# A change to a kernel

A Trainium2 kernel in Tile for eight cores. Each change is traced through the code before it is run; then its result is given, and at the end why.

## The inputs

From the reference program:

~~~python
kernel_name = 'mk_xattn_ffn_d1_seqx_r2_4c7ecb'
~~~

The reference program's inputs, by name, type and shape, before any split over the cores:

~~~text
x: bfloat16 [16, 512, 512]
ctx_1024: bfloat16 [16, 77, 512]
L0_xattn_w_sim: bfloat16 [1536]
L0_xattn_b_sim: bfloat16 [1]
L0_xattn_W_qv: bfloat16 [2048, 512]
L0_xattn_b_qv: bfloat16 [512]
L0_ffn_W1: bfloat16 [512, 2048]
L0_ffn_b1: bfloat16 [2048]
L0_ffn_quantum_phases: bfloat16 [2048]
L0_ffn_quantum_weights_real: bfloat16 [2048]
L0_ffn_quantum_weights_imag: bfloat16 [2048]
L0_ffn_W2: bfloat16 [2048, 512]
L0_ffn_b2: bfloat16 [512]
~~~

## The kernel

This version passes the check below. Parts that the changes do not touch are left out, as marked.

~~~python
import math
import concourse.tile as tile
from concourse import bass, mybir
from concourse.libnrt import (
    PhysicalAddress,
    get_dma_mask_from_physical,
    logical_to_physical_core_id,
)
from concourse.masks import make_identity
BF = mybir.dt.bfloat16
F32 = mybir.dt.float32
I32 = mybir.dt.int32
I16 = mybir.dt.int16
ALU = mybir.AluOpType
ACTF = mybir.ActivationFunctionType
AX = mybir.AxisListType
NB = 2
S = 512
D = 512
J = 77
F = 2048
T = 4
K = 4
# ... lines 24 to 26 left out
UNIT = TURN / (2.0 * math.pi)
RAD = (2.0 * math.pi / TURN) * (1.0 - 3e-7)
# ... lines 29 to 31 left out
def kernel(tc, ins, outs):
# ... lines 33 to 45 left out
    const = es.enter_context(tc.tile_pool(name="const", bufs=1))
    wk = es.enter_context(tc.tile_pool(name="wk", bufs=2))
    ff = es.enter_context(tc.tile_pool(name="ff", bufs=3))
    ps_h = es.enter_context(tc.tile_pool(name="ps_h", bufs=4, space=bass.MemoryType.PSUM))
    ps_a = es.enter_context(tc.tile_pool(name="ps_a", bufs=3, space=bass.MemoryType.PSUM))
    ps_t = es.enter_context(tc.tile_pool(name="ps_t", bufs=1, space=bass.MemoryType.PSUM))
# ... lines 52 to 55 left out
    def landing(i, rank, c0, c1):
        if i < T:
            return landD[i][rank, :, c0:c1]
        return landS[:, i - T, rank - 1, c0:c1]
    with es, tc.collective(
        replica_groups=[list(range(8))], shared_outs=[a[:] for a in landD] + [landS[:]], sems=len(groups)
    ) as cc:
        xs = [const.tile([128, T, D], BF, name=f"xs{b}") for b in range(NB)]
        hq = [const.tile([J, D], BF, name=f"hq{b}") for b in range(NB)]
        wq = const.tile([128, 4, K, D], BF, name="wq")
        w1 = const.tile([128, K, F], BF, name="w1")
        w2 = const.tile([128, M, D], BF, name="w2")
        prm = const.tile([64, 128], BF, name="prm")
        wsr = const.tile([12, 128], BF, name="wsr")
        b2t = const.tile([128, D], BF, name="b2t")
        hqWs = [const.tile([J + 1, D], BF, name=f"hqW{b}") for b in range(NB)]
        ATs = [const.tile([J + 1, S], BF, name=f"AT{b}") for b in range(NB)]
# ... lines 73 to 79 stand in the diff
                )
        wqv = W_qv.rearrange("(g k p) n -> p g k n", g=4, p=128)
        nc.sync.dma_start(out=wq[:, 1], in_=wqv[:, 1])
        nc.sync.dma_start(out=hq[1][:], in_=ctx[1])
        for b in range(NB):
            nc.sync.dma_start(out=hqWs[b][J : J + 1, :], in_=b_qv[:].unsqueeze(0))
        nc.sync.dma_start(out=wq[:, 2], in_=wqv[:, 2])
        nc.sync.dma_start(out=xs[1][:], in_=xv[1])
        for g in (3, 0):
            nc.sync.dma_start(out=wq[:, g], in_=wqv[:, g])
        for i, v in enumerate((th, wr, wi, b1)):
            nc.sync.dma_start(
                out=prm[16 * i : 16 * i + 16, :],
# ... lines 93 to 106 left out
        ident = const.tile([128, 128], BF, name="ident")
# ... lines 108 to 110 left out
        epsT = const.tile([128, 1], F32, name="epsT")
        nc.vector.memset(epsT[:], EPS)
        nc.scalar.preload_act_table_set("natural_log_exp_and_others")
        mhalf = const.tile([128, T], F32, name="mhalf")
# ... lines 115 to 117 left out
        def warm(n):
            wp = ps_h.tile([128, S], F32, name="wp", tag="h")
            for i in range(n):
                nc.tensor.matmul(
                    wp[:], lhsT=ones[:, 0:128], rhs=ones[:], start=True, stop=True
                )
# ... lines 124 to 144 stand in the diff
                ph[:, 0], thT, UNIT, 0.0, op0=ALU.mult, op1=ALU.add
            )
            nc.gpsimd.tensor_scalar(
                ph[:, 1], thT, UNIT, TURN / 4, op0=ALU.mult, op1=ALU.add
            )
            ph16 = phs[:].bitcast(I16)[:, 0 : 4 * M : 2]
            phf = const.tile([128, M], F32, name="phf")
# ... lines 152 to 154 left out
        def ffn_gain():
            wrT, wiT = prmT[:, M : 2 * M], prmT[:, 2 * M : 3 * M]
            ph16 = phs[:].bitcast(I16)[:, 0 : 4 * M : 2]
            nc.scalar.activation(sc[:], ph16, ACTF.Sin, scale=RAD)
            g2 = const.tile([128, M], F32, name="g2")
            nc.gpsimd.tensor_mul(gg[:], sc[:, M : 2 * M], wrT)
            nc.gpsimd.tensor_mul(g2[:], sc[:, 0:M], wiT)
            nc.gpsimd.tensor_add(gg[:], gg[:], g2[:])
            nc.gpsimd.tensor_mul(gg[:], gg[:], wiT)
            nc.gpsimd.tensor_scalar_mul(gg[:], gg[:], 0.1)
        def rstd(mv, rs, a, b):
            ve = wk.tile([128, T], F32, name="ve")
            nc.gpsimd.tensor_scalar_add(ve[:, a:b], mv[:, a:b, 1], EPS)
            nc.gpsimd.tensor_tensor(
# ... lines 169 to 175 stand in the diff
            sts = [bstat(src(t)) for t in ts]
            for t, st_ in zip(ts, sts):
                nc.vector.bn_aggr(mv[:, t, :], st_[:])
        def evac(eng, dst, src):
            if eng is nc.scalar:
# ... lines 181 to 198 stand in the diff
            for n, shape, dt in (
                ("mv", [128, T, 2], F32),
                ("rs", [128, T], F32),
                ("hqT", [128, K, J], BF),
                ("G", [128, K, J], BF),
                ("srow", [1, T, J], BF),
                ("nmx", [128, T], F32),
                ("ex", [128, T, J], BF),
                ("rsum", [128, T], F32),
                ("An", [128, T, J], BF),
                ("e", [128, T], BF),
                ("ngm", [128, 1], F32),
                ("hcs", [128, K], F32),
                ("x1", [128, T, D], F32),
                ("mv2", [128, T, 2], F32),
                ("rs2", [128, T], F32),
            ):
                q[n] = const.tile(shape, dt, name=f"{n}{b}")
            scr = const.tile([128, M, S], BF, name=f"scr{b}")
            q["scr"] = scr
            q["xn"] = scr[:, 0:4, :]
# ... lines 220 to 252 stand in the diff
        alv = const.tile([128, 1], F32, name="alv")
        def a_sum(b, t):
            junk = wk.tile([128, D], BF, name="junk")
            nc.scalar.activation(
                junk[:], xs[b][:, t, :], ACTF.Identity, accum_out=asum[:]
            )
        def a_mean():
            nc.scalar.mul(amean[:], asum[:], -1.0 / D)
        def a_ssq(b, t):
            junk = wk.tile([128, D], BF, name="junk")
            nc.scalar.activation(
                junk[:], xs[b][:, t, :], ACTF.Square, bias=amean[:], accum_out=assq[:]
            )
        def a_rstd(b, t):
            nc.scalar.activation(alv[:], assq[:], ACTF.Ln, scale=1.0 / D, bias=epsT[:])
            nc.scalar.activation(
                st[b]["rs"][:, t : t + 1], alv[:], ACTF.Exp, scale=-0.5
            )
        def a_apply(b, t):
            nc.vector.tensor_scalar(
                st[b]["xn"][:, t, :],
                xs[b][:, t, :],
                amean[:],
                st[b]["rs"][:, t : t + 1],
                op0=ALU.add,
                op1=ALU.mult,
            )
        def tok_apply(b, t):
            mv, rs, xn = (st[b][n] for n in ("mv", "rs", "xn"))
            nc.vector.tensor_scalar(
                xn[:, t, :],
                xs[b][:, t, :],
                mv[:, t, 0:1],
                rs[:, t : t + 1],
# ... lines 287 to 328 stand in the diff
                    lhsT=w2c[:, k : k + 1],
                    rhs=hqT[:, k, :],
                    start=(k == 0),
                    stop=(k == K - 1),
                )
            st[b]["sp"] = sp
        def ctx_rowev(b):
# ... lines 336 to 346 stand in the diff
                    rhs=wq[:, 1, k, :],
# ... lines 348 to 360 stand in the diff
            )
            for i in range(2):
                t = 2 * h + i
                for k in range(K):
                    nc.tensor.matmul(
                        sim[:, i, 0:J],
                        lhsT=xnT[:, k, t * 128 : (t + 1) * 128],
                        rhs=G[:, k, :],
                        start=False,
# ... lines 370 to 378 stand in the diff
                nmx[:, 2 * h : 2 * h + 2],
                sim[:, :, 0:J],
                axis=AX.X,
                op=ALU.max,
                negate=True,
            )
        def smax_exp(b, h):
            sim, nmx, ex, rsum = (st[b][n] for n in (f"sim{h}", "nmx", "ex", "rsum"))
            for i in range(2):
                t = 2 * h + i
                nc.scalar.activation(
                    ex[:, t, :],
                    sim[:, i, 0:J],
                    ACTF.Exp,
                    bias=nmx[:, t : t + 1],
                    accum_out=rsum[:, t : t + 1],
                )
        def gmax(b):
# ... lines 397 to 420 stand in the diff
            )
        def sim_t(t, pool, tag):
            G, srow, xnT = (st[0][n] for n in ("G", "srow", "xnT"))
            sim = pool.tile([128, 128], F32, name="simt", tag=tag)
            nc.tensor.matmul(
                sim[:, 0:J], lhsT=ones[0:1, 0:128], rhs=srow[:, 0, :],
                start=True, stop=False,
            )
            for k in range(K):
                nc.tensor.matmul(
                    sim[:, 0:J],
                    lhsT=xnT[:, k, t * 128 : (t + 1) * 128],
                    rhs=G[:, k, :],
# ... lines 434 to 437 left out
        def max_t(t):
            nc.vector.tensor_reduce(
                st[0]["nmx"][:, t : t + 1],
                st[0][f"simt{t}"][:, 0:J],
                axis=AX.X,
                op=ALU.max,
                negate=True,
            )
        def exp_t(t):
            nc.scalar.activation(
                st[0]["ex"][:, t, :],
                st[0][f"simt{t}"][:, 0:J],
                ACTF.Exp,
                bias=st[0]["nmx"][:, t : t + 1],
                accum_out=st[0]["rsum"][:, t : t + 1],
            )
        def rec_t(t):
            rinv = wk.tile([128, 1], F32, name="rinvt", bufs=4)
            nc.vector.reciprocal(rinv[:], st[0]["rsum"][:, t : t + 1])
            st[0][f"rinvt{t}"] = rinv
        def an_t(t):
# ... lines 459 to 472 stand in the diff
                    lhsT=hq[0][:, k * 128 : (k + 1) * 128],
                    rhs=ATs[0][0:J, t * 128 : (t + 1) * 128],
                    start=True,
                    stop=True,
# ... lines 477 to 483 stand in the diff
            cs = slice(t * 128, (t + 1) * 128)
            nc.vector.tensor_mul(
                st[0]["z"][:, :, cs], st[0]["xnT"][:, :, cs], st[0][f"qpt{t}"][:]
            )
        def arecip(b, h):
            rinv = wk.tile([128, 2], F32, name="rinv", bufs=4)
            nc.vector.reciprocal(rinv[:], st[b]["rsum"][:, 2 * h : 2 * h + 2])
            st[b][f"rinv{h}"] = rinv
        def anorm(b, h):
            ts = slice(2 * h, 2 * h + 2)
            rinv = st[b][f"rinv{h}"]
            nc.vector.tensor_tensor(
                st[b]["An"][:, ts, :],
                st[b]["ex"][:, ts, :],
# ... lines 498 to 516 stand in the diff
                        hc[:, k : k + 1],
                        lhsT=xn[:, t, k * 128 : (k + 1) * 128],
                        rhs=e[:, t : t + 1],
                        start=(t == 0),
                        stop=(t == T - 1),
                    )
            for t in range(T):
                nc.tensor.matmul(
                    hc[:, 4:5],
                    lhsT=ones[:, 0:128],
                    rhs=e[:, t : t + 1],
# ... lines 528 to 533 stand in the diff
        def wprep(b, k, pool=False):
            Wp, hcs = st[b]["Wp"], st[b]["hcs"]
            w4 = wk.tile([128, D], BF, name="w4", bufs=4)
            if pool:
                nc.gpsimd.tensor_scalar(
                    w4[:], wq[:, 3, k, :], hcs[:, k : k + 1], 1.0,
                    op0=ALU.mult, op1=ALU.mult,
                )
            else:
                nc.scalar.activation(
                    w4[:], wq[:, 3, k, :], ACTF.Identity, scale=hcs[:, k : k + 1]
                )
            st[b][f"w4{k}"] = w4
        def wadd(b, k, eng=nc.vector):
# ... lines 548 to 555 stand in the diff
                lhsT=hq[b][:, k * 128 : (k + 1) * 128],
                rhs=ATs[b][0:J, :],
# ... lines 558 to 568 stand in the diff
            )
        def mix_head(b, t, pool=ps_a, tag="acc"):
            acc = pool.tile([128, D], F32, name="acc", tag=tag)
            ts = slice(t * 128, (t + 1) * 128)
            nc.tensor.matmul(
                acc[:], lhsT=ATs[b][:, ts], rhs=hqWs[b][:], start=True, stop=False
            )
            st[b][f"acc{t}"] = acc
        def mix_body(b, t, ks=range(K)):
            z, acc = st[b]["z"], st[b][f"acc{t}"]
            ts = slice(t * 128, (t + 1) * 128)
            for k in ks:
                nc.tensor.matmul(
                    acc[:], lhsT=z[:, k, ts], rhs=wq[:, 2, k, :],
                    start=False, stop=False,
                )
# ... lines 585 to 591 stand in the diff
                nc.tensor.matmul(
                    qp[:, i, :],
                    lhsT=hq[b][:, k * 128 : (k + 1) * 128],
                    rhs=ATs[b][0:J, h * 256 : (h + 1) * 256],
# ... lines 596 to 606 stand in the diff
                st[b]["z"][:, ks, cs], st[b]["xnT"][:, ks, cs], st[b][f"qph{h}{p}"][:]
            )
        def mix_w(b, t):
            xnT, Wp, acc = st[b]["xnT"], st[b]["Wp"], st[b][f"acc{t}"]
            ts = slice(t * 128, (t + 1) * 128)
            for k in range(K):
                nc.tensor.matmul(
                    acc[:], lhsT=xnT[:, k, ts], rhs=Wp[:, k, :],
                    start=False, stop=(k == K - 1),
                )
        def resid(b, t):
            x1 = st[b]["x1"]
            nc.vector.tensor_add(x1[:, t, :], st[b][f"acc{t}"][:], xs[b][:, t, :])
# ... lines 620 to 627 left out
        sq2 = const.tile([128, T], F32, name="sq2")
        nmrs = [const.tile([128, T], F32, name=f"nmr{b}") for b in range(NB)]
        def resid0(t):
            nc.vector.scalar_tensor_tensor(
                st[0]["x1"][:, t, :],
                st[0][f"acc{t}"][:],
                1.0,
                xs[0][:, t, :],
                op0=ALU.mult,
                op1=ALU.add,
                accum_out=sm2[:, t : t + 1],
            )
        def mean0(t):
            nc.scalar.mul(nm2[:, t : t + 1], sm2[:, t : t + 1], -1.0 / D)
        def ssq0(t):
            junk = wk.tile([128, D], BF, name="junk")
            nc.scalar.activation(
                junk[:],
                st[0]["x1"][:, t, :],
                ACTF.Square,
# ... lines 648 to 660 stand in the diff
            if b:
                mean = st[b]["mv2"][:, a:e, 0]
                nc.gpsimd.tensor_mul(nmr, mean, rs2)
                nc.gpsimd.tensor_scalar(
                    nmr, nmr, -1.0, 1.0, op0=ALU.mult, op1=ALU.mult
                )
            else:
                nc.gpsimd.tensor_mul(nmr, nm2[:, a:e], rs2)
        def n2_apply(b, t):
            xn2 = wk.tile([128, D], BF, name="xn2", bufs=4)
            nc.gpsimd.tensor_scalar(
                xn2[:],
                st[b]["x1"][:, t, :],
                st[b]["rs2"][:, t : t + 1],
                nmrs[b][:, t : t + 1],
                op0=ALU.mult,
                op1=ALU.add,
            )
            st[b][f"xn2{t}"] = xn2
        def n2_applyv(t):
            xn2 = wk.tile([128, D], BF, name="xn2", bufs=4)
            nc.vector.tensor_scalar(
                xn2[:],
                st[0]["x1"][:, t, :],
                nm2[:, t : t + 1],
                st[0]["rs2"][:, t : t + 1],
                op0=ALU.add,
# ... lines 688 to 695 stand in the diff
                nc.gpsimd.tensor_add(x1[:, t, :], x1[:, t, :], b2t[:])
        acts = [const.tile([128, M, S], BF, name="act0"), st[0]["scr"]]
        pend = []
        def f1_sin(q):
# ... lines 700 to 702 left out
            nc.scalar.activation(
                sn[:].rearrange("p n w -> p (n w)"),
                yi[:].rearrange("p n w -> p (n w)").bitcast(I16)[:, 0 : 2 * S : 2],
                ACTF.Sin,
                scale=RAD,
# ... lines 708 to 742 left out
        def ffn1(b, m0, m1, c0=0, c1=S):
            xn2T = st[b]["xn2T"]
            w = c1 - c0
            n = S // w
            for m in range(m0, m1, n):
# ... lines 748 to 758 left out
                for i in range(n):
                    nc.scalar.activation(
# ... lines 761 to 763 left out
                        scale=0.1 * UNIT,
                        bias=phb[:, m + i : m + i + 1],
# ... lines 766 to 772 left out
        def ffn2(b, t, parts=1):
            x1 = st[b]["x1"]
            w = D // parts
            for c in range(0, D, w):
                acc = ps_a.tile([128, w], F32, name="acc2", tag="acc")
# ... lines 778 to 787 left out
                nc.vector.tensor_add(
                    ys[:, b * T + t, c : c + w], acc[:], x1[:, t, c : c + w]
# ... lines 790 to 795 left out
            for _ in range(n):
                next(g)
# ... lines 798 to 978 stand in the diff
            mix_w(1, 0)
            resid(1, 0)
            ffn1(0, 3, 4)
            mix_w(1, 1)
# ... lines 983 to 985 left out
            mix_z(1, 3)
            rstats(1, 1)
            n2_rstd(1, 0, 2)
            n2_apply(1, 0)
            n2_apply(1, 1)
            ffn1(0, 5, 6)
            mix_w(1, 2)
            resid(1, 2)
            ffn1(0, 6, 7)
            mix_w(1, 3)
# ... lines 996 to 1000 left out
            n2_apply(1, 2)
            n2_apply(1, 3)
            add_b2(0)
            add_b2(1)
# ... lines 1005 to 1013 stand in the diff
            f = chain(*(ffn2(0, t) for t in range(T)), ffn2(1, 0), ffn2(1, 1))
            for p in range(8):
# ... lines 1016 to 1031 left out
        ):
            rank = arm.logical % 8
            if rank == 0:
# ... lines 1035 to 1045 left out
                for g, (i, c0, c1) in enumerate(groups):
# ... lines 1047 to 1050 left out
                    else:
                        src = landS[:, i - T, :, c0:c1]
                        cc.wait_inc(cc.sems[g], inc, acquire=[src])
# ... lines 1054 to 1072 left out
~~~

## The check

Each version is built for the chip and then run in the instruction-level simulator with its race detector on. The run must end, and the outputs must be finite and agree with the reference within bounds. A version can fail by a data race, a semaphore race, a deadlock, NaN or inf, wrong values, a read of memory that it has not written, or a refusal by the build. The simulator fills memory that was never written with NaN and refuses most reads of bytes that still belong to an earlier tile. Tile gives a tile its slot at its first write; tiles of one tag take their slots in the order in which the code first writes them, while other ready work may be reordered; a deadlock over slots is found when the kernel is built.

## Change 1, to the kernel above

~~~diff
--- before.py
+++ after.py
@@ -73,7 +73,7 @@
         xv = [x[b].rearrange("(t p) d -> p t d", p=128) for b in range(NB)]
         for t in range(T):
             nc.sync.dma_start(out=xs[0][:, t, :], in_=xv[0][:, t, :])
-            if t == 0:
+            if t == 1:
                 nc.sync.dma_start(out=hq[0][:], in_=ctx[0])
                 nc.sync.dma_start(
                     out=wsr[:], in_=w_sim.rearrange("(m p) -> m p", p=128)
@@ -124,21 +124,24 @@
         warm(6)
         wcol = const.tile([128, 12], F32, name="wcol")
         w2c = const.tile([128, K], BF, name="w2c")
-        def sim_params():
-            pw = ps_a.tile([128, 12], BF, name="pw", tag="acc")
-            nc.tensor.transpose(pw[:], wsr[:], ident[:12, :12])
-            nc.scalar.copy(wcol[:], pw[:])
-            nc.scalar.copy(w2c[:], pw[:, 4:8])
+        pre = {}
+        def pw_pe(pool, tag):
+            pre["pw"] = pool.tile([128, 12], BF, name="pw", tag=tag)
+            nc.tensor.transpose(pre["pw"][:], wsr[:], ident[:12, :12])
+        def pw_ev():
+            nc.scalar.copy(wcol[:], pre["pw"][:])
+            nc.scalar.copy(w2c[:], pre["pw"][:, 4:8])
         prmT = const.tile([128, 64], F32, name="prmT")
         phb = const.tile([128, M], F32, name="phb")
         gg = const.tile([128, M], F32, name="gg")
         b1T = prmT[:, 48:64]
         sc = const.tile([128, 2 * M], F32, name="sc")
         phs = const.tile([128, 2 * M], I32, name="phs")
-        def ffn_params():
-            pp = ps_t.tile([128, 64], BF, name="pp", tag="tp")
-            nc.tensor.transpose(pp[:], prm[:], ident[:64, :64])
-            nc.scalar.copy(prmT[:], pp[:])
+        def pp_pe(pool, tag):
+            pre["pp"] = pool.tile([128, 64], BF, name="pp", tag=tag)
+            nc.tensor.transpose(pre["pp"][:], prm[:], ident[:64, :64])
+        def pp_ev():
+            nc.scalar.copy(prmT[:], pre["pp"][:])
             thT = prmT[:, 0:M]
             ph = phs[:].rearrange("p (a m) -> p a m", a=2)
             nc.gpsimd.tensor_scalar(
@@ -169,7 +172,7 @@
                 rs[:, a:b], ve[:, a:b], mhalf[:, a:b], op=ALU.pow
             )
         def bstat(src):
-            st_ = wk.tile([128, 6], F32, name="st_", bufs=4)
+            st_ = wk.tile([128, 6], F32, name="st_", bufs=8)
             nc.vector.bn_stats(st_[:], src)
             return st_
         def stats(mv, ts, src):
@@ -181,18 +184,15 @@
                 nc.scalar.copy(dst, src)
             else:
                 eng.tensor_copy(dst, src)
-        def transpose_in(src, dst, t, eng, alt=False):
-            evac_in(dst, t, eng, transpose_pe(src, alt))
-        def evac_in(dst, t, eng, tp):
-            evac(eng, dst[:, :, t * 128 : (t + 1) * 128], tp[:])
-        def transpose_pe(src, alt):
-            pool, tag = {False: (ps_t, "tp"), True: (ps_h, "h"), "a": (ps_a, "acc")}[alt]
+        def transpose_pe(src, pool, tag):
             tp = pool.tile([128, K, 128], BF, name="tp", tag=tag)
             for k in range(K):
                 nc.tensor.transpose(
                     tp[:, k, :], src[:, k * 128 : (k + 1) * 128], ident[:]
                 )
             return tp
+        def transpose_ev(dst, t, eng, tp):
+            evac(eng, dst[:, :, t * 128 : (t + 1) * 128], tp[:])
         st = [dict() for _ in range(NB)]
         for b in range(NB):
             q = st[b]
@@ -220,33 +220,20 @@
             q["xnT"] = scr[:, 4:8, :]
             q["Wp"] = scr[:, 8:12, :]
             q["z"] = q["xn2T"] = scr[:, 12:16, :]
-        def tok_stats(b, ts):
-            stats(st[b]["mv"], ts, lambda t: xs[b][:, t, :])
-        def g_act(k):
-            nc.scalar.activation(
-                st[0]["G"][:, k, :],
-                st[0]["hqT"][:, k, :],
-                ACTF.Identity,
-                scale=wcol[:, 8 + k : 9 + k],
-                bias=wcol[:, k : k + 1],
-            )
-        def ag(t):
-            nc.vector.bn_aggr(st[0]["mv"][:, t, :], st[0][f"bs{t}"][:])
-        def bs(t):
-            st[0][f"bs{t}"] = bstat(xs[0][:, t, :])
+        def bs(b, t):
+            st[b][f"bs{t}"] = bstat(xs[b][:, t, :])
+        def ag(b, t):
+            nc.vector.bn_aggr(st[b]["mv"][:, t, :], st[b][f"bs{t}"][:])
         def tok_ln(b, a, e):
             lv = wk.tile([128, T], F32, name="lvt", bufs=4)
             nc.scalar.activation(
                 lv[:, a:e], st[b]["mv"][:, a:e, 1], ACTF.Ln, bias=epsT[:]
             )
-            st[b]["lv"] = lv
+            st[b][f"lv{a}"] = lv
         def tok_exp(b, a, e):
             nc.scalar.activation(
-                st[b]["rs"][:, a:e], st[b]["lv"][:, a:e], ACTF.Exp, scale=-0.5
-            )
-        def tok_rstd(b, a, e):
-            tok_ln(b, a, e)
-            tok_exp(b, a, e)
+                st[b]["rs"][:, a:e], st[b][f"lv{a}"][:, a:e], ACTF.Exp, scale=-0.5
+            )
         asum = const.tile([128, 1], F32, name="asum")
         amean = const.tile([128, 1], F32, name="amean")
         assq = const.tile([128, 1], F32, name="assq")
@@ -287,42 +274,31 @@
                 op0=ALU.subtract,
                 op1=ALU.mult,
             )
-        def tok_T(b, t, eng, alt=False):
-            transpose_in(st[b]["xn"][:, t, :], st[b]["xnT"], t, eng, alt)
-        def T_pe(t, alt):
-            st[0][f"tp{t}"] = transpose_pe(st[0]["xn"][:, t, :], alt)
-        def T_ev(t, eng):
-            evac_in(st[0]["xnT"], t, eng, st[0][f"tp{t}"])
-        def ctx_side(b):
-            ctx_hp(b)
-            ctx_ev(b)
-        def ctx_hp(b):
-            pool, tag = (ps_h, "h") if b else (ps_t, "tp")
+        def T_pe(b, t, pool, tag):
+            st[b][f"tp{t}"] = transpose_pe(st[b]["xn"][:, t, :], pool, tag)
+        def T_ev(b, t, eng):
+            transpose_ev(st[b]["xnT"], t, eng, st[b][f"tp{t}"])
+        def ctx_hp(b, pool, tag):
             hp = pool.tile([128, K, J + 1], BF, name="hp", tag=tag)
             for k in range(K):
                 nc.tensor.transpose(
                     hp[:, k, 0:J], hq[b][:, k * 128 : (k + 1) * 128], ident[:J, :J]
                 )
             st[b]["hp"] = hp
-        def ctx_ev(b):
-            hqT, G = st[b]["hqT"], st[b]["G"]
-            nc.scalar.copy(hqT[:], st[b]["hp"][:, :, 0:J])
-            for k in range(K if b else 2):
-                k = K - 1 - k
-                nc.gpsimd.tensor_scalar(
-                    G[:, k, :],
-                    hqT[:, k, :],
-                    wcol[:, 8 + k : 9 + k],
-                    wcol[:, k : k + 1],
-                    op0=ALU.mult,
-                    op1=ALU.add,
-                )
-        def ctx_row(b):
-            ctx_rowmm(b)
-            ctx_rowev(b)
-        def ctx_rowmm(b):
+        def hq_ev(b):
+            nc.scalar.copy(st[b]["hqT"][:], st[b]["hp"][:, :, 0:J])
+        def g_make(b, k, e):
+            out_, in_ = st[b]["G"][:, k, :], st[b]["hqT"][:, k, :]
+            w3, w1_ = wcol[:, 8 + k : 9 + k], wcol[:, k : k + 1]
+            if e == "A":
+                nc.scalar.activation(out_, in_, ACTF.Identity, scale=w3, bias=w1_)
+            else:
+                (nc.gpsimd if e == "G" else nc.vector).tensor_scalar(
+                    out_, in_, w3, w1_, op0=ALU.mult, op1=ALU.add
+                )
+        def ctx_rowmm(b, pool, tag):
             hqT = st[b]["hqT"]
-            sp = ps_h.tile([1, J], F32, name="sp", tag="h")
+            sp = pool.tile([1, J], F32, name="sp", tag=tag)
             for k in range(K):
                 nc.tensor.matmul(
                     sp[:],
@@ -336,11 +312,9 @@
             nc.scalar.copy(
                 st[b]["srow"][:], st[b]["sp"][:].unsqueeze(1).to_broadcast([1, T, J])
             )
-        def ctx_w2(b, a=0, e=K, ev=True):
-            if a == 0:
-                st[b]["hw"] = ps_h.tile([J, D], F32, name="hw", tag="h")
-            hw = st[b]["hw"]
-            for k in range(a, e):
+        def ctx_w2(b, pool, tag):
+            hw = st[b]["hw"] = pool.tile([J, D], F32, name="hw", tag=tag)
+            for k in range(K):
                 nc.tensor.matmul(
                     hw[:],
                     lhsT=st[b]["hqT"][:, k, :],
@@ -348,13 +322,11 @@
                     start=(k == 0),
                     stop=(k == K - 1),
                 )
-            if e == K and ev:
-                ctx_w2ev(b)
         def ctx_w2ev(b):
             nc.scalar.copy(hqWs[b][0:J, :], st[b]["hw"][:])
-        def simil(b, h):
+        def simil(b, h, pool, tag):
             G, srow, xnT = (st[b][n] for n in ("G", "srow", "xnT"))
-            sim = ps_h.tile([128, 2, 128], F32, name="sim", tag="h")
+            sim = pool.tile([128, 2, 128], F32, name="sim", tag=tag)
             nc.tensor.matmul(
                 sim[:, :, 0:J], lhsT=ones[0:1, 0:128], rhs=srow[:, 0:2, :],
                 start=True, stop=False,
@@ -370,9 +342,6 @@
                         stop=(i == 1 and k == K - 1),
                     )
             st[b][f"sim{h}"] = sim
-        def smax(b, h):
-            smax_max(b, h)
-            smax_exp(b, h)
         def smax_max(b, h):
             sim, nmx = st[b][f"sim{h}"], st[b]["nmx"]
             nc.vector.tensor_reduce(
@@ -397,24 +366,23 @@
             m1 = wk.tile([128, 1], BF, name="m1")
             nc.vector.tensor_reduce(m1[:], st[b]["nmx"][:], axis=AX.X, op=ALU.min)
             st[b]["m1"] = m1
-        def gmaxT(b):
-            m1 = st[b]["m1"]
-            pool, tag = (ps_h, "h") if b else (ps_t, "tp")
+        def gmaxT(b, pool, tag):
             mp = pool.tile([1, 128], BF, name="mp", tag=tag)
-            nc.tensor.transpose(mp[:], m1[:], ident[:])
+            nc.tensor.transpose(mp[:], st[b]["m1"][:], ident[:])
             st[b]["mp"] = mp
         def gmax2(b):
             mg = wk.tile([1, 1], BF, name="mg")
             nc.vector.tensor_reduce(mg[:], st[b]["mp"][:], axis=AX.X, op=ALU.min)
             st[b]["mg"] = mg
-        def gmax3(b):
-            pool, tag = ps_a, "acc"
-            mb = pool.tile([128, 1], F32, name="mb", tag=tag)
+        def mb_pe(b, pool, tag):
+            mb = st[b]["mb"] = pool.tile([128, 1], F32, name="mb", tag=tag)
             nc.tensor.matmul(
                 mb[:], lhsT=ones[0:1, 0:128], rhs=st[b]["mg"][:],
                 start=True, stop=True,
             )
-            nc.vector.tensor_copy(st[b]["ngm"][:], mb[:])
+        def mb_ev(b):
+            nc.vector.tensor_copy(st[b]["ngm"][:], st[b]["mb"][:])
+        def e_act(b):
             nc.scalar.activation(
                 st[b]["e"][:], st[b]["nmx"][:], ACTF.Exp,
                 scale=-1.0, bias=st[b]["ngm"][:],
@@ -459,14 +427,14 @@
             nc.vector.tensor_scalar_mul(
                 st[0]["An"][:, t, :], st[0]["ex"][:, t, :], st[0][f"rinvt{t}"][:]
             )
-        def at_t(t, eng, pool=ps_t, tag="tp"):
+        def at_t(t, pool, tag):
             ap_ = pool.tile([J, 128], BF, name="apt", tag=tag)
             nc.tensor.transpose(ap_[:], st[0]["An"][:, t, :], ident[:])
             st[0][f"ap{t}"] = ap_
         def atev_t(t, eng):
             evac(eng, ATs[0][0:J, t * 128 : (t + 1) * 128], st[0][f"ap{t}"][:])
-        def qm_t(t, act=True):
-            qp = ps_h.tile([128, K, 128], F32, name="qpt", tag="h")
+        def qm_t(t, pool, tag):
+            qp = pool.tile([128, K, 128], F32, name="qpt", tag=tag)
             for k in range(K):
                 nc.tensor.matmul(
                     qp[:, k, :],
@@ -477,7 +445,7 @@
                 )
             st[0][f"qpt{t}"] = qp
         def qs_t(t):
-            qs = wk.tile([128, K, 128], BF, name="qst", bufs=3)
+            qs = wk.tile([128, K, 128], BF, name="qst", bufs=4)
             nc.scalar.copy(qs[:], st[0][f"qpt{t}"][:])
             st[0][f"qpt{t}"] = qs
         def z_t(t):
@@ -498,19 +466,21 @@
                 rinv[:].unsqueeze(2).to_broadcast([128, 2, J]),
                 op=ALU.mult,
             )
-        def attn_t(b, h, pool, tag, eng):
+        def at_pe(b, h, pool, tag):
             An = st[b]["An"]
             ap_ = pool.tile([J, 2, 128], BF, name="ap_", tag=tag)
             for i in range(2):
                 nc.tensor.transpose(ap_[:, i, :], An[:, 2 * h + i, :], ident[:])
+            st[b][f"ap{h}"] = ap_
+        def at_ev(b, h, eng):
             evac(
                 eng,
                 ATs[b][0:J, h * 256 : (h + 1) * 256],
-                ap_[:].rearrange("j t p -> j (t p)"),
-            )
-        def pooled(b):
+                st[b][f"ap{h}"][:].rearrange("j t p -> j (t p)"),
+            )
+        def pooled_pe(b, pool, tag):
             xn, e = st[b]["xn"], st[b]["e"]
-            hc = ps_h.tile([128, 8], F32, name="hc", tag="h")
+            hc = st[b]["hc"] = pool.tile([128, 8], F32, name="hc", tag=tag)
             for k in range(K):
                 for t in range(T):
                     nc.tensor.matmul(
@@ -528,6 +498,8 @@
                     start=(t == 0),
                     stop=(t == T - 1),
                 )
+        def pooled_v(b):
+            hc = st[b]["hc"]
             zi = wk.tile([128, 1], F32, name="zi")
             nc.vector.reciprocal(zi[:], hc[:, 4:5])
             nc.vector.tensor_scalar_mul(st[b]["hcs"][:], hc[:, 0:4], zi[:])
@@ -548,8 +520,7 @@
             eng.tensor_add(
                 st[b]["Wp"][:, k, :], st[b][f"w4{k}"][:], wq[:, 0, k, :]
             )
-        def qmm(b, k):
-            pool, tag = (ps_h, "h") if b or k % 2 else (ps_a, "acc")
+        def qm_pe(b, k, pool, tag):
             qp = pool.tile([128, S], F32, name="qp", tag=tag)
             nc.tensor.matmul(
                 qp[:],
@@ -558,11 +529,11 @@
                 start=True,
                 stop=True,
             )
-            if k % 2:
-                qs = wk.tile([128, S], BF, name="qs")
-                nc.scalar.copy(qs[:], qp[:])
-                qp = qs
             st[b][f"qp{k}"] = qp
+        def qm_ev(b, k):
+            qs = wk.tile([128, S], BF, name="qs", bufs=4)
+            nc.scalar.copy(qs[:], st[b][f"qp{k}"][:])
+            st[b][f"qp{k}"] = qs
         def zmul(b, k):
             nc.vector.tensor_mul(
                 st[b]["z"][:, k, :], st[b]["xnT"][:, k, :], st[b][f"qp{k}"][:]
@@ -585,7 +556,7 @@
         def mix_z(b, t, pool=ps_a, tag="acc"):
             mix_head(b, t, pool, tag)
             mix_body(b, t)
-        def qmmh(b, h, p, pool, tag):
+        def qmh_pe(b, h, p, pool, tag):
             qp = pool.tile([128, 2, 256], F32, name="qph", tag=tag)
             for i in range(2):
                 k = 2 * p + i
@@ -596,11 +567,11 @@
                     start=True,
                     stop=True,
                 )
-            if p:
-                qs = wk.tile([128, 2, 256], BF, name="qsh")
-                nc.scalar.copy(qs[:], qp[:])
-                qp = qs
             st[b][f"qph{h}{p}"] = qp
+        def qmh_ev(h, p):
+            qs = wk.tile([128, 2, 256], BF, name="qsh", bufs=4)
+            nc.scalar.copy(qs[:], st[0][f"qph{h}{p}"][:])
+            st[0][f"qph{h}{p}"] = qs
         def zmulh(b, h, p):
             ks, cs = slice(2 * p, 2 * p + 2), slice(h * 256, (h + 1) * 256)
             nc.vector.tensor_mul(
@@ -648,13 +619,14 @@
                 bias=nm2[:, t : t + 1],
                 accum_out=sq2[:, t : t + 1],
             )
-        def rstd0(a, e):
-            lv = wk.tile([128, T], F32, name="lv")
+        lv0 = const.tile([128, T], F32, name="lv0")
+        def rstd0_ln(a, e):
             nc.scalar.activation(
-                lv[:, a:e], sq2[:, a:e], ACTF.Ln, scale=1.0 / D, bias=epsT[:]
-            )
+                lv0[:, a:e], sq2[:, a:e], ACTF.Ln, scale=1.0 / D, bias=epsT[:]
+            )
+        def rstd0_ex(a, e):
             nc.scalar.activation(
-                st[0]["rs2"][:, a:e], lv[:, a:e], ACTF.Exp, scale=-0.5
+                st[0]["rs2"][:, a:e], lv0[:, a:e], ACTF.Exp, scale=-0.5
             )
         def n2_shift(b, a, e):
             rs2, nmr = st[b]["rs2"][:, a:e], nmrs[b][:, a:e]
@@ -688,8 +660,13 @@
                 op1=ALU.mult,
             )
             st[0][f"xn2{t}"] = xn2
-        def n2_T(b, t, eng, alt=False):
-            transpose_in(st[b][f"xn2{t}"][:], st[b]["xn2T"], t, eng, alt)
+        def n2T_pe(b, t, pool, tag):
+            st[b][f"tq{t}"] = transpose_pe(st[b][f"xn2{t}"][:], pool, tag)
+        def n2T_ev(b, t, eng):
+            transpose_ev(st[b]["xn2T"], t, eng, st[b][f"tq{t}"])
+        def n2_T(b, t, eng, pool=ps_t, tag="tp"):
+            n2T_pe(b, t, pool, tag)
+            n2T_ev(b, t, eng)
         def add_b2(b):
             x1 = st[b]["x1"]
             for t in range(T):
@@ -798,181 +775,228 @@
         V, A = nc.vector, nc.scalar
         E = mybir.EngineType
         with tc.manual_schedule(engines={E.PE, E.Activation, E.DVE, E.Pool}):
-            bs(0)
-            ag(0)
-            sim_params()
-            tok_ln(0, 0, 1)
-            ctx_side(0)
-            tok_exp(0, 0, 1)
-            bs(1)
-            ag(1)
+            bs(0, 0)
+            bs(0, 1)
+            ctx_hp(0, ps_t, "tp")
+            pw_pe(ps_a, "acc")
+            ag(0, 0)
+            ag(0, 1)
+            hq_ev(0)
+            bs(0, 2)
+            pw_ev()
+            tok_ln(0, 0, 2)
+            g_make(0, 2, "G")
+            warm(1)
+            ctx_rowmm(0, ps_h, "h")
+            g_make(0, 0, "A")
+            bs(0, 3)
+            tok_exp(0, 0, 2)
+            g_make(0, 3, "G")
+            ctx_rowev(0)
+            ag(0, 2)
+            g_make(0, 1, "G")
+            ag(0, 3)
+            tok_apply(0, 1)
+            tok_ln(0, 2, 3)
+            tok_ln(0, 3, 4)
             tok_apply(0, 0)
-            g_act(0)
-            g_act(1)
-            ctx_rowmm(0)
-            warm(1)
-            bs(2)
-            tok_ln(0, 1, 2)
-            ctx_rowev(0)
-            tok_exp(0, 1, 2)
-            T_pe(0, False)
-            T_ev(0, V)
-            tok_apply(0, 1)
-            ag(2)
-            sim_t(0, ps_a, "acc")
-            T_pe(1, True)
-            tok_ln(0, 2, 3)
+            tok_exp(0, 2, 3)
+            warm(2)
+            T_pe(0, 1, ps_t, "tp")
+            tok_exp(0, 3, 4)
+            tok_apply(0, 2)
+            T_pe(0, 0, ps_h, "h")
+            tok_apply(0, 3)
+            T_pe(0, 2, ps_h, "h")
+            T_ev(0, 1, V)
+            T_pe(0, 3, ps_h, "h")
+            T_ev(0, 2, A)
+            T_ev(0, 0, V)
+            sim_t(1, ps_h, "h")
+            T_ev(0, 3, V)
+            sim_t(0, ps_h, "h")
+            max_t(1)
+            sim_t(2, ps_h, "h")
+            exp_t(1)
             max_t(0)
+            sim_t(3, ps_h, "h")
             exp_t(0)
-            tok_exp(0, 2, 3)
-            T_ev(1, V)
-            bs(3)
-            sim_t(1, ps_a, "acc")
-            tok_apply(0, 2)
+            max_t(2)
+            ctx_w2(0, ps_h, "h")
+            rec_t(1)
+            exp_t(2)
+            max_t(3)
             rec_t(0)
-            ag(3)
+            an_t(1)
+            exp_t(3)
+            rec_t(2)
             an_t(0)
-            max_t(1)
-            at_t(0, V)
-            T_pe(2, True)
-            T_ev(2, A)
-            atev_t(0, V)
-            exp_t(1)
-            tok_ln(0, 3, 4)
-            ctx_w2(0, 0, 4, False)
-            tok_exp(0, 3, 4)
-            qm_t(0)
-            qs_t(0)
-            sim_t(2, ps_a, "acc")
-            rec_t(1)
-            tok_apply(0, 3)
-            an_t(1)
-            at_t(1, V)
-            T_pe(3, True)
-            max_t(2)
+            an_t(2)
+            rec_t(3)
+            gmax(0)
+            at_t(0, ps_t, "tp")
+            at_t(1, ps_h, "h")
+            an_t(3)
+            at_t(2, ps_h, "h")
+            ctx_w2ev(0)
+            gmaxT(0, ps_h, "h")
+            ctx_hp(1, ps_a, "acc")
             atev_t(1, V)
-            z_t(0)
-            ctx_w2ev(0)
-            exp_t(2)
-            mix_head(0, 0)
-            mix_body(0, 0)
-            T_ev(3, V)
-            qm_t(1)
+            atev_t(2, V)
+            gmax2(0)
+            qm_t(1, ps_h, "h")
+            a_sum(1, 3)
+            bs(1, 0)
+            mb_pe(0, ps_h, "h")
+            at_t(3, ps_h, "h")
+            qm_t(2, ps_h, "h")
             qs_t(1)
-            sim_t(3, ps_h, "h")
-            rec_t(2)
-            max_t(3)
-            an_t(2)
-            gmax(0)
-            exp_t(3)
-            at_t(2, V)
-            gmaxT(0)
-            atev_t(2, V)
-            z_t(1)
-            gmax2(0)
-            mix_head(0, 1)
-            mix_body(0, 1)
-            qm_t(2)
-            qs_t(2)
-            gmax3(0)
-            rec_t(3)
-            an_t(3)
-            at_t(3, V)
+            mix_head(0, 1, ps_a, "acc")
+            mb_ev(0)
             atev_t(3, V)
             z_t(2)
-            pooled(0)
-            qm_t(3)
-            ctx_hp(1)
-            mix_z(0, 2)
+            mix_head(0, 2, ps_a, "acc")
+            e_act(0)
+            qm_t(3, ps_h, "h")
+            a_mean()
+            hq_ev(1)
+            pooled_pe(0, ps_h, "h")
+            z_t(1)
+            a_ssq(1, 3)
+            g_make(1, 2, "G")
+            atev_t(0, V)
+            bs(1, 2)
+            mix_body(0, 1)
+            g_make(1, 3, "G")
+            qs_t(3)
+            pooled_v(0)
+            a_rstd(1, 3)
+            ag(1, 2)
             z_t(3)
-            wprep(0, 0)
-            wprep(0, 3, True)
-            wprep(0, 2, True)
-            wprep(0, 1)
-            ctx_ev(1)
-            wadd(0, 2, nc.gpsimd)
-            a_sum(1, 3)
-            wadd(0, 3)
-            wadd(0, 0)
-            wadd(0, 1)
-            mix_z(0, 3, ps_h, "h")
-            a_mean()
-            ctx_rowmm(1)
+            wprep(0, 0, True)
+            qm_t(0, ps_h, "h")
+            wprep(0, 2, False)
+            mix_head(0, 0, ps_a, "acc")
+            a_apply(1, 3)
+            ctx_rowmm(1, ps_h, "h")
+            wprep(0, 1, True)
+            bs(1, 1)
+            qs_t(0)
+            T_pe(1, 3, ps_t, "tp")
+            mix_head(0, 3, ps_h, "h")
+            wadd(0, 2, V)
+            wadd(0, 0, nc.gpsimd)
+            tok_ln(1, 2, 3)
+            mix_body(0, 3)
+            wprep(0, 3, False)
+            ag(1, 1)
+            z_t(0)
+            wadd(0, 1, V)
+            tok_exp(1, 2, 3)
             ctx_rowev(1)
-            ctx_w2(1, 0, 4, False)
-            a_ssq(1, 3)
+            tok_apply(1, 2)
+            g_make(1, 0, "G")
+            mix_body(0, 0)
+            wadd(0, 3, V)
+            g_make(1, 1, "G")
+            T_ev(1, 3, V)
+            ag(1, 0)
+            T_pe(1, 2, ps_t, "tp")
+            tok_ln(1, 0, 2)
+            mix_w(0, 1)
+            tok_exp(1, 0, 2)
+            T_ev(1, 2, V)
+            tok_apply(1, 1)
+            tok_apply(1, 0)
+            T_pe(1, 1, ps_t, "tp")
+            resid0(1)
+            T_pe(1, 0, ps_h, "h")
+            mix_w(0, 0)
+            T_ev(1, 1, V)
+            mean0(1)
+            T_ev(1, 0, V)
+            ssq0(1)
+            simil(1, 1, ps_h, "h")
+            resid0(0)
+            simil(1, 0, ps_h, "h")
+            smax_max(1, 1)
+            mean0(0)
+            mix_w(0, 3)
+            ssq0(0)
+            smax_max(1, 0)
+            gmax(1)
+            smax_exp(1, 0)
+            mix_body(0, 2)
+            resid0(3)
+            smax_exp(1, 1)
+            arecip(1, 0)
+            rstd0_ln(0, 2)
+            mix_w(0, 2)
+            mean0(3)
+            anorm(1, 0)
+            ssq0(3)
+            arecip(1, 1)
+            anorm(1, 1)
+            rstd0_ex(0, 2)
+            at_pe(1, 0, ps_t, "tp")
+            rstd0_ln(3, 4)
+            at_pe(1, 1, ps_h, "h")
+            n2_shift(0, 0, 2)
+            resid0(2)
+            ctx_w2(1, ps_h, "h")
+            at_ev(1, 0, A)
+            n2_apply(0, 1)
+            rstd0_ex(3, 4)
+            at_ev(1, 1, V)
+            mean0(2)
+            n2_applyv(0)
+            ssq0(2)
+            qm_pe(1, 0, ps_h, "h")
+            n2_applyv(3)
+            gmaxT(1, ps_t, "tp")
+            qm_pe(1, 3, ps_h, "h")
+            qm_pe(1, 2, ps_h, "h")
             ctx_w2ev(1)
-            a_rstd(1, 3)
-            tok_stats(1, [0, 1, 2])
-            tok_rstd(1, 0, 3)
-            a_apply(1, 3)
-            mix_w(0, 0)
-            mix_w(0, 1)
-            for t in range(3):
-                tok_apply(1, t)
-            tok_T(1, 3, A, True)
-            tok_T(1, 0, V)
-            tok_T(1, 1, A, True)
-            tok_T(1, 2, V, True)
-            resid0(0)
-            simil(1, 0)
-            simil(1, 1)
-            smax(1, 0)
-            smax(1, 1)
-            gmax(1)
-            resid0(1)
-            mix_w(0, 2)
-            gmaxT(1)
-            ffn_params()
-            mean0(0)
-            mean0(1)
-            ssq0(0)
-            ssq0(1)
-            arecip(1, 0)
-            arecip(1, 1)
-            anorm(1, 0)
-            anorm(1, 1)
             gmax2(1)
-            resid0(2)
-            mean0(2)
-            ssq0(2)
-            rstd0(0, 3)
-            attn_t(1, 0, ps_t, "tp", V)
-            attn_t(1, 1, ps_h, "h", V)
-            mix_w(0, 3)
-            n2_shift(0, 0, 3)
-            n2_apply(0, 0)
-            n2_apply(0, 1)
+            qm_pe(1, 1, ps_a, "acc")
+            zmul(1, 3)
+            rstd0_ln(2, 3)
+            mb_pe(1, ps_h, "h")
+            n2T_pe(0, 0, ps_t, "tp")
+            rstd0_ex(2, 3)
+            mb_ev(1)
+            qm_ev(1, 1)
+            mix_head(1, 0, ps_a, "acc")
+            zmul(1, 2)
+            n2_shift(0, 2, 3)
+            n2T_pe(0, 1, ps_h, "h")
             n2_apply(0, 2)
-            resid0(3)
-            for k in range(K):
-                qmm(1, k)
+            e_act(1)
+            pp_pe(ps_h, "h")
+            zmul(1, 1)
+            mix_head(1, 1, ps_a, "acc")
+            n2T_ev(0, 1, A)
+            pooled_pe(1, ps_h, "h")
             zmul(1, 0)
-            zmul(1, 1)
-            mean0(3)
-            ssq0(3)
-            gmax3(1)
-            rstd0(3, 4)
-            zmul(1, 2)
-            zmul(1, 3)
-            mix_head(1, 0)
-            mix_body(1, 0, (0, 1))
-            n2_T(0, 0, V)
-            mix_body(1, 0, (2, 3))
-            n2_applyv(3)
-            n2_T(0, 1, V, True)
-            pooled(1)
-            wprep(1, 0, True)
+            pp_ev()
+            n2T_ev(0, 0, A)
+            n2T_pe(0, 2, ps_h, "h")
+            pooled_v(1)
+            mix_body(1, 0)
+            ffn_gain()
+            n2T_ev(0, 2, V)
             wprep(1, 1, True)
-            wprep(1, 2)
-            wprep(1, 3)
-            n2_T(0, 2, V)
-            n2_T(0, 3, V, True)
-            mix_z(1, 1)
-            ffn_gain()
+            n2T_pe(0, 3, ps_t, "tp")
+            wprep(1, 3, True)
+            wadd(1, 1, V)
+            mix_body(1, 1)
+            wprep(1, 0, False)
+            n2T_ev(0, 3, V)
+            wprep(1, 2, True)
+            wadd(1, 0, V)
             ffn1(0, 0, 1)
-            for k in range(K):
-                wadd(1, k)
+            wadd(1, 3, nc.gpsimd)
+            wadd(1, 2, V)
             ffn1(0, 1, 2)
             mix_z(1, 2)
             ffn1(0, 2, 3)
@@ -1005,9 +1029,9 @@
             ffn1(0, 8, 9)
             n2_T(1, 0, A)
             ffn1(0, 9, 11)
-            n2_T(1, 1, V, "a")
+            n2_T(1, 1, V, ps_a, "acc")
             ffn1(0, 11, 14)
-            n2_T(1, 2, A, "a")
+            n2_T(1, 2, A, ps_a, "acc")
             ffn1(0, 14, 15)
             n2_T(1, 3, V)
             ffn1(0, 15, 16)
~~~

### Trace

1. The hunks in order.
   - DMA: `hq[0]` and `wsr` load after `xs[0]` tile 1.
   - `sim_params` and `ffn_params` split into `pw_pe/pw_ev` and `pp_pe/pp_ev`, through dict `pre`.
   - `st_` bufs goes 4 to 8.
   - `transpose_in/evac_in` become `transpose_pe(src, pool, tag)` and `transpose_ev`.
   - `bs`, `ag` take `b`; `lv` is keyed by `a`.
   - Context, similarity, max, transpose, pooling and `qm` helpers take pool and tag and separate PE work from evacuation.
   - `qst` bufs 3 to 4, `qs` 2 to 4, `qsh` 2 to 4; `lv0` is one const tile, with `rstd0` split in two.
   - `n2_T` takes pool and tag.
   - The manual schedule is rewritten for PE, Activation, DVE and Pool; two late `n2_T` calls now name `ps_a, "acc"`.

2. DMA. Does moving the `hq[0]` load leave a consumer ahead of it? The loop still reaches `t == 1` once, and `ctx_hp(0, ...)` and `pw_pe` come in the schedule, far below. The loads are written first.

3. `ps_t` has one slot, so the check is whether each tile's last reader stands above the next first write. The order is:
   - `ctx_hp(0)` read by `hq_ev(0)`.
   - `T_pe(0,1)` read by `T_ev(0,1,V)`.
   - `at_t(0)` read by `atev_t(0,V)`, which stands well before `T_pe(1,3,ps_t)`.
   - `T_ev(1,3,V)` before `T_pe(1,2)`; `T_ev(1,2,V)` before `T_pe(1,1)`; `T_ev(1,1,V)` before `at_pe(1,0)`.
   - `at_ev(1,0,A)` before `gmaxT(1)`; `gmax2(1)` before `n2T_pe(0,0)`; `n2T_ev(0,0,A)` before `n2T_pe(0,3)`.
   
   Every slot wait points upward in the code.

4. `ps_a` has three slots. First `pw` (freed by `pw_ev`), `hp` of batch 1 (freed by `hq_ev(1)`), then acc1. acc2 takes the `pw` slot. acc0 takes the `hp` slot, and `hq_ev(1)` is above `mix_head(0, 0`. Live: acc1, acc2, acc0. `qm_pe(1, 1, ps_a` follows `resid0(1)`; `mix_head(1, 0` and `mix_head(1, 1` follow `resid0(0)` and `resid0(2)`. `mix_z(1, 2)` needs a fourth slot and gets that of `qp1`, whose only reader is `qm_ev(1, 1)`, printed earlier; `zmul(1, 1)` reads the SBUF copy. No wait on later work appears.

5. `ps_h` has four slots; the live sets are counted at each first write.
   - The warm tiles have no reader and end with their matmuls; `sp` ends at `ctx_rowev(0)`.
   - tp0, tp2, tp3 are live, then `sim_t(1)` is the fourth at most, after `T_ev(0,2,A)` and `T_ev(0,0,V)`.
   - At `sim_t(3)`: sim0, sim2, sim3, with `exp_t(1)` already above.
   - At `ctx_w2(0)`: sim2, sim3, hw.
   - At `gmaxT(0)`: apt1, apt2, mp, since `ctx_w2ev(0)` is just above.
   - At `qm_t(2)`: qpt1, mb, apt3, qpt2, exactly four.
   
   Is `qm_t(3)` then a fifth? Above it stand `qs_t(1)`, `mb_ev(0)`, `atev_t(3, V)` and `z_t(2)`, which free all four.

6. `ps_h` continued. `pooled_pe(0)`: qpt3 and hc. `qm_t(0)`: `qs_t(3)` and `pooled_v(0)` are above. `mix_head(0,3,ps_h)`: sp and acc3, since `qs_t(0)` is above. `simil(1,0)`: acc3 and two sims. `qm_pe(1,2)`: hw, qp0, qp3, qp2, four, as `at_ev(1,1,V)` freed the transpose. The next user is `mb_pe(1)`, after `ctx_w2ev(1)` and `zmul(1,3)`. Then `n2T_pe(0,1)` has qp0 and tq1 after `zmul(1,2)` and `mb_ev(1)`; `pp_pe` makes three; `pooled_pe(1)` follows `n2T_ev(0,1,A)`: qp0, pp, hc. `n2T_pe(0,2)` follows `pp_ev()`. The pool never needs a fifth bank.

7. Are any values read before their writer is issued in batch 0? `tok_ln(0,0,2)` follows `ag` 0 and 1; `tok_ln(0,2,3)` and `(0,3,4)` follow `ag` 2 and 3. `lv0`, `lv2`, `lv3` match the `tok_exp` starts 0, 2, 3. All four G columns (2, 0, 3, 1) and `ctx_rowev(0)` precede `sim_t(1)`. Each `sim_t` follows its `T_ev`. `gmax(0)` follows four `max_t`. Each `qm_t` follows its `atev_t`. `z_t(2)` has no `qs_t(2)` before it: it reads PSUM itself as its single PSUM input, which the Trainium skill's PSUM page permits to VectorE.

8. Mixing in batch 0. `mix_body` 1, 3, 0, 2 follow `z_t` 1, 3, 0, 2. `mix_w(0,1)` is the first reader of `Wp`, after `wadd` 2, 0, 1, 3. `resid0` order 1, 0, 3, 2 follows each `mix_w`. Each group opens with `mix_head` `start=True` in its own full bank (512 fp32), so an interleaved `start` elsewhere clears no bits of it; the PSUM page gives the cleared region as one bank.

9. Norm of batch 0. Could column 3 lack its shift? `n2_shift` runs for 0:2 and 2:3 only; token 3 uses `n2_applyv(3)`, which reads `nm2` and `rs2`, and `rstd0_ex(3, 4)` is above. `n2_apply(0,1)` and `(0,2)` have `nmr`. `n2T_ev` writes `xn2T`, the same bytes as `z`, after all four `mix_body(0, ·)`; Tile orders that write after the reads. All four `n2T_ev` precede `ffn1(0, 0, 1)`, as do `pp_ev` and `ffn_gain`.

10. Batch 1. Its `bs` calls are 0, 2, 1, and `ag` 2, 1, 0 follow; token 3 uses `a_*`. `tok_ln(1,0,2)` follows `ag(1,0)`. G columns 2, 3, 0, 1 and `ctx_rowev(1)` precede `simil(1,1)`. `gmax(1)` follows both `smax_max`. `mix_body(1,0)` follows zmul 3, 2, 1, 0. `hqWs[1]` is written by `ctx_w2ev(1)` before `mix_head(1,0)`. The four `wadd(1, ·)` precede `mix_w(1, 0)`.

11. SBUF rings: `qst` sees three tiles, `qs` one, `w4` eight with the first four read by `wadd` before batch 1's `wprep`, `xn2` order 1, 0, 3, 2. Growth is about 3 KiB per partition; the total cannot be formed from the printed lines.

12. Names: is a deleted helper still called? Printed calls of `n2_T(1, 0, A)` and `n2_T(1, 3, V)` match the new defaults. `stats` and `rstd` remain for `rstats` and `n2_rstd`, whose bodies are left out. GpSimd gets only SBUF operands in `g_make`, `wprep` and `wadd`.

13. The riskiest new access is the four-deep `ps_h` run at `qm_pe(1, 2, ps_h, "h")`; `at_ev(1, 1, V)` and, for the next tile, `ctx_w2ev(1)` close it. No fault was found on the printed lines, so the forecast is that the check will pass, with the unformed SBUF total as the remaining doubt.

Verdict before the run: it passes the check (chance of passing: 88 in 100).

### Result

The version passed the check.

## Why change 1 passed

A near version read memory that it had not written, or went out of bounds:

~~~text
concourse.bass_interp.WorkerFailure: Worker process crashed during simulation: 1 (exit code 1), 2 (exit code 1), 3 (exit code 1), 4 (exit code 1), 5 (exit code 1), 6 (exit code 1), 7 (exit code 1), 8 (exit code 1)
Worker 1 raised RuntimeError: Attempt to read data for sbuf tensor lvt_271 (id: 81) accessed memory that's uninitialized
(The other workers' errors are in this exception's `raised`, and on stderr.)
~~~

From that version to this one:

~~~diff
--- before.py
+++ after.py
@@ -230,8 +230,8 @@
                 lv[:, a:e], st[b]["mv"][:, a:e, 1], ACTF.Ln, bias=epsT[:]
             )
-            st[b]["lv"] = lv
+            st[b][f"lv{a}"] = lv
         def tok_exp(b, a, e):
             nc.scalar.activation(
-                st[b]["rs"][:, a:e], st[b]["lv"][:, a:e], ACTF.Exp, scale=-0.5
+                st[b]["rs"][:, a:e], st[b][f"lv{a}"][:, a:e], ACTF.Exp, scale=-0.5
             )
         asum = const.tile([128, 1], F32, name="asum")
~~~

The place where it could most easily have broken is the variance buffer of batch 0. The new schedule issues `tok_ln(0, 2, 3)` and `tok_ln(0, 3, 4)` back to back, and only then `tok_exp(0, 2, 3)` and `tok_exp(0, 3, 4)`. Each `tok_ln` makes a fresh `lvt` tile and writes only columns `a:e`: column 2 in one tile, column 3 in the next. `st[b][f"lv{a}"] = lv` keeps both, so each `tok_exp` finds the tile whose column it reads.

The near version stored every tile under `st[b]["lv"]`. There the second `tok_ln` replaced the first, so `tok_exp(0, 2, 3)` read column 2 of a tile holding only column 3. Its message reports an uninitialized read of "sbuf tensor lvt_271", a tile of this name. The call is not named, but these lines are the only difference, and every other `tok_exp` of the schedule reads the tile of the last `tok_ln` issued before it for its batch, so the read is that of `tok_exp(0, 2, 3)`.

The kernel before change 1 also used the single name. There each `tok_ln` was followed by its own `tok_exp` before the next `tok_ln`, which protected it. The rule comes from the code (a dictionary key holds only the latest tile stored under it) and from the message (unwritten bytes are refused).

On a chip. No chip run of this version is shown, and a pass in the simulator leaves that open.

The trace in hindsight. The forecast was right. Step 7 decided it: "`lv0`, `lv2`, `lv3` match the `tok_exp` starts 0, 2, 3", which is exactly what the near version lacked. The slot counts of steps 3 to 6 recount correctly. Step 13 named the `ps_h` run at `qm_pe(1, 2, ps_h, "h")` as the riskiest access, whereas the near version broke at the `lvt` tile that step 7 had already closed. Step 12 leaned on left-out bodies for `rstats` and `n2_rstd`, and step 11 left the SBUF total unformed; the pass settles both for this build.

To carry over. When a reordered schedule issues a helper twice before its consumer, check that the dictionary key holding its tile differs per call, and that each consumer's columns were written in the tile it finds.
